# A change to a kernel

A Trainium2 kernel in Tile. Each change is traced through the code before it is run; then its result is given, and at the end why.

## The inputs

The reference program's inputs, by name, type and shape:

~~~text
x: float32 [32, 512, 64]
adj: float32 [512, 512]
L0_gnn_weight_self: float32 [64, 64]
L0_gnn_weight_neighbor: float32 [64, 64]
L0_gnn_bias: float32 [64]
L1_gnn_net_params: float32 [8192]
L2_gnn_W: float32 [64, 64]
L2_gnn_a: float32 [128]
L3_gnn_Wh: float32 [8, 64, 128]
L3_gnn_bh: float32 [8, 128]
L3_gnn_W_out: float32 [1024, 64]
L3_gnn_b_out: float32 [64]
~~~

## The kernel

This version passes the check below. Parts that the changes do not touch are left out, as marked.

~~~python
from contextlib import ExitStack
import concourse.bass as bass
import concourse.tile as tile
from concourse import mybir
from concourse.masks import make_identity
from concourse._compat import with_exitstack
F32 = mybir.dt.float32
AF = mybir.ActivationFunctionType
OP = mybir.AluOpType
AX = mybir.AxisListType
PSUM = bass.MemoryType.PSUM
P = 128
LN_EPS = 1e-5
GAT_NEG = -9000000000000000.0
FLOW_NEG = -1e16
BIG = 3.0e38
@with_exitstack
def fast_form(
    ctx: ExitStack,
    tc: tile.TileContext,
    x: bass.AP,
    adj: bass.AP,
# ... lines 23 to 34 left out
):
    nc = tc.nc
    B, N, F = x.shape
    C = N // P
    H, _, D = w_heads.shape
    G = min(8, B)
    NG = B // G
    F2 = 2 * F
    Q = P // 32
    const = ctx.enter_context(tc.tile_pool(name="const", bufs=1))
    xpool = ctx.enter_context(tc.tile_pool(name="xpool", bufs=1))
    tiny = ctx.enter_context(tc.tile_pool(name="tiny", bufs=4))
    ident = const.tile([P, P], F32, name="ident")
    make_identity(nc, ident)
    eps = const.tile([P, 1], F32, name="eps")
    nc.vector.memset(eps, LN_EPS)
    warm = tiny.tile([P, 1], F32, name="warm")
    nc.scalar.activation(warm, eps, AF.Sqrt)
    early = ctx.enter_context(tc.tile_pool(name="early", bufs=1))
    setup_ctx = ExitStack()
    setup = setup_ctx.enter_context(tc.tile_pool(name="setup", bufs=1))
    adj_p = setup.tile([P, C, C, P], F32, name="adj_p")
    adj_raw = setup.tile([P, C, N], F32, name="adj_raw", tag="raw")
    xs = [xpool.tile([P, G, C, F], F32, name=f"x{g}") for g in range(NG)]
    def load_x(g, k, step):
        nc.sync.dma_start(
            xs[g][:, k : k + step],
            x[g * G + k : g * G + k + step].rearrange("b (p c) f -> p b c f", c=C),
        )
# ... lines 64 to 66 left out
    def load_blockdiag(src, name):
        t = setup.tile([P, F2], F32, name=name)
        nc.vector.memset(t, 0.0)
        for k in range(2):
            nc.gpsimd.dma_start(t[k * F : (k + 1) * F, k * F : (k + 1) * F], src)
        return t
    ws2 = load_blockdiag(w_self, "ws2")
# ... lines 74 to 77 left out
    def load_row(src, name):
        t = setup.tile([P, F], F32, name=name)
        nc.gpsimd.dma_start(
            t, bass.AP(tensor=src.tensor, offset=src.offset, ap=[[0, P], [1, F]])
        )
        return t
    bias0_b = load_row(bias0, "bias0_b")
    a12 = const.tile([P, 2], F32, name="a12")
    b_out2 = const.tile([P, 1], F32, name="b_out2")
    wh_sb = const.tile([P, H, D], F32, name="wh_sb")
    for k in range(2):
        rows = slice(k * F, (k + 1) * F)
        nc.gpsimd.dma_start(a12[rows, :], a_gat.rearrange("(o f) -> f o", f=F))
        nc.gpsimd.dma_start(b_out2[rows, :], b_out.rearrange("(f o) -> f o", o=1))
        nc.sync.dma_start(wh_sb[rows], w_heads.rearrange("h f d -> f h d"))
    for k in range(4, G, 2):
# ... lines 94 to 96 left out
    wo_sb = const.tile([P, H, F], F32, name="wo_sb")
    nc.sync.dma_start(wo_sb, w_out.rearrange("(h d) f -> d h f", d=D))
    bh_raw = setup.tile([H, D], F32, name="bh_raw")
    nc.gpsimd.dma_start(bh_raw, b_heads)
    wgv = setup.tile([P, F + 1], F32, name="wgv")
    bh = const.tile([P, H], F32, name="bh")
    m2 = const.tile([P, H, F], F32, name="m2")
    bh01 = const.tile([P, H], F32, name="bh01")
    wa1 = setup.tile([P, P], F32, name="wa1")
    adj_t_ctx = ExitStack()
    adj_t_pool = adj_t_ctx.enter_context(tc.tile_pool(name="adjt", bufs=1))
    adj_t = adj_t_pool.tile([P, C, N], F32, name="adj_t")
    adj_f = adj_p.rearrange("p c k q -> p c (k q)")
    flow_neg = const.tile([P, C, N], F32, name="flow_neg")
    BC = B * C
    least = const.tile([P, BC + 1], F32, name="least")
    sound = const.tile([P, 2 + 2 * C], F32, name="sound")
    unsound = const.tile([1, 1], F32, name="unsound")
    least_out = const.tile([P, B // 2], F32, name="least_out")
    E_MAX = 5.0
    def masks():
        nc.vector.tensor_scalar(flow_neg, adj_f, 0.0, FLOW_NEG, op0=OP.is_equal, op1=OP.mult)
    root_d = const.tile([P, C], F32, name="root_d")
    urow = const.tile([P, N], F32, name="urow")
    def scales():
        own = tiny.tile([P, C], F32, name="own_edge")
# ... lines 123 to 130 left out
        root = tiny.tile([P, C], F32, name="root")
# ... lines 132 to 146 left out
    def judge_rows(c):
# ... lines 148 to 152 left out
        )
        nc.vector.tensor_tensor(t, t, adj_f[:, c], OP.subtract)
        nc.vector.scalar_tensor_tensor(t, t, -1.0, t, op0=OP.mult, op1=OP.max)
        nc.vector.scalar_tensor_tensor(
# ... lines 157 to 164 left out
    def halves(k):
        return slice(k * F, (k + 1) * F)
    def row_pair(name):
        return pairs_of[0].tile([P, 2, N], F32, name=name, tag="row")
    acc_of, pairs_of = [], []
    def acc(name, shape):
        return acc_of[0].tile(shape, F32, name=name, tag=acc_of[1])
    def judge():
        own = tiny.tile([P, 1], F32, name="own")
        nc.vector.tensor_reduce(own, sound, AX.X, OP.min)
        ps = acc("own_ps", [1, P])
        nc.tensor.transpose(ps, own, ident)
        nc.vector.tensor_reduce(unsound, ps, AX.X, OP.min)
        nc.vector.tensor_scalar(unsound, unsound, 0.0, None, op0=OP.is_equal)
    def order_adj():
        for c in range(C):
            (nc.vector.tensor_copy if c % 2 == 0 else nc.scalar.copy)(
                adj_p[:, c], adj_raw[:, c].rearrange("p (q k) -> p k q", k=C)
            )
    def transpose_adj(ps):
        for k in range(C):
            pt = ps.tile([P, N], F32, name="pt", tag="ps")
            for c in range(C):
                nc.tensor.transpose(pt[:, c * P : (c + 1) * P], adj_p[:, c, k, :], ident)
            nc.scalar.copy(adj_t[:, k, :], pt)
    def gat_weights():
# ... lines 191 to 196 left out
        wa = setup.tile([P, 2], F32, name="wa")
# ... lines 198 to 200 left out
        size = tiny.tile([P, 2], F32, name="size")
# ... lines 202 to 208 left out
    def flow_weights():
        whT = pairs_of[0].tile([P, H, 2, F], F32, name="whT", tag="row")
# ... lines 211 to 233 left out
    def pair_transpose(ps_pool, sb_tile, h, tag, evac, ps_tag="ps"):
        pt = ps_pool.tile([P, N], F32, name=f"{tag}_ps", tag=ps_tag)
        for c in range(C):
            nc.tensor.transpose(pt[:, c * P : (c + 1) * P], h[:, c], ident)
        t = sb_tile(tag)
        evac(t, pt)
        return t
    LATE = 7
    ROOM = 6
    tops = [const.tile([P, 32], F32, name=f"top{i}") for i in range(2)]
    for t in tops:
        nc.gpsimd.memset(t, 0.0)
    ones = const.tile([P, 32], F32, name="ones32")
    nc.gpsimd.memset(ones, 1.0)
    class Pair:
        def begin(self):
            self.p = {}
            self.top = tops[0]
            tops.append(tops.pop(0))
        def features(self, step):
            pass
        def make_hx(self):
            pass
        def make_g(self):
            pass
        def make_gs(self):
            pass
        def judge_product(self):
            pass
        def make_v(self):
            pass
        def y_pe(self):
            pass
        def y_act(self):
            pass
        def y_dve(self):
            pass
        def back(self):
            pass
        def back_dve(self):
            pass
        def back_pool(self):
            pass
        def store(self):
            pass
        def scores(self, r):
            g, x = self.terms()
            ps = ps_s.tile([P, 2, N], F32, name="s_ps", tag="s")
            self.s_ps[r] = ps
            for k in range(2):
                nc.tensor.matmul(
                    ps[:, k], lhsT=g[halves(k), r * P : (r + 1) * P], rhs=x[halves(k), :],
                    start=True, stop=True,
                )
        def maxima(self, r):
            if r == 0:
                self.begin()
            ps = self.s_ps.pop(r)
            self.p[r] = pbuf.tile([P, 2, N], F32, name="p_att")
            for k in range(2):
                at = k * C + r
                nc.vector.tensor_tensor_reduce(
                    out=self.p[r][:, k], in0=ps[:, k], in1=flow_neg[:, r], scale=-1.0,
                    scalar=BIG, op0=OP.add, op1=OP.min, accum_out=self.top[:, at : at + 1],
                )
        def spread_out(self):
            t = tiny.tile([P, 32], F32, name="top_t")
            nc.vector.transpose(t, self.top)
            self.top_row = dram.tile([2 * C, P], F32, name="top_row")
            for q in range(Q):
                nc.sync.dma_start(
                    self.top_row[:, q * 32 : (q + 1) * 32], t[q * 32 : q * 32 + 2 * C, :]
                )
        def spread_in(self):
            self.topb = wk.tile([P, 2, N], F32, name="topb")
            nc.sync.dma_start(
                self.topb.rearrange("p k n -> p (k n)"),
                self.top_row.rearrange("(o r) p -> o (r p)", o=1).to_broadcast([P, 2 * N]),
            )
        def shift(self, r):
            nc.gpsimd.tensor_tensor(self.p[r], self.p[r], self.topb, OP.subtract)
        def exps(self, r):
            to = self.p[r]
            if r % 2:
                to = self.joined = ps_s.tile([P, 2, N], F32, name="e_ps", tag="s")
            nc.scalar.activation(to, self.p[r], AF.Exp, scale=-1.0)
        def join(self, r):
            nc.vector.tensor_tensor(self.p[r], self.joined, self.p[r - 1], OP.add)
        def values(self, j):
            if j == 0:
                self.av = ps_v.tile([P, N], F32, name="av")
            for k in range(2):
                nc.tensor.matmul(
                    self.av[halves(k), :],
                    lhsT=self.v(k, j) if j % 2 else self.less_next(k, j),
                    rhs=self.p[j][:, k],
                    start=(j == 0), stop=(j == C - 1),
                )
        def totals(self):
            ps = ps_m.tile([P, N], F32, name="tot_ps", tag="m")
            for e in range(2):
                for k in range(2):
                    q = (2 * k + e) * 32
                    nc.tensor.matmul(
                        ps[q : q + 32, :], lhsT=ones, rhs=self.p[2 * e + 1][:, k],
                        start=True, stop=True,
                    )
            self.tot = wk.tile([P, N], F32, name="tot", bufs=1)
            self.parts = tiny.tile([P, 2, 8], F32, name="parts")
            nc.scalar.copy(self.tot, ps)
        def totals_out(self, e, queue):
            rows = self.tot.rearrange("(k e r) n -> k e r n", k=2, e=2)
            queue.dma_start(
                self.parts[:, e], rows[:, e, 0].rearrange("k (g i) -> k g i", i=8)
            )
        def recips(self):
            self.rec = tiny.tile([P, 8], F32, name="rec_flow")
            nc.vector.tensor_reduce(
                self.rec, self.parts.rearrange("p e i -> p i e"), AX.X, OP.add
            )
            nc.vector.reciprocal(self.rec, self.rec)
        def recips_out(self):
            self.rec_row = dram.tile([2, N], F32, name="rec_row")
            nc.sync.dma_start(
                self.rec_row.rearrange("k (g i) -> (k g) i", i=8), self.rec
            )
        def recips_in(self):
            self.recb = wk.tile([P, N], F32, name="recb")
            for k in range(2):
                nc.sync.dma_start(
                    self.recb[halves(k), :], self.rec_row[k : k + 1, :].to_broadcast([F, N])
                )
        def normalize(self):
            self.o = wk.tile([P, N], F32, name="o_att")
            nc.vector.tensor_tensor(self.o, self.av, self.recb, OP.mult)
    class Heads(Pair):
# ... lines 370 to 374 left out
        def __init__(self, b, i):
            self.b, self.i = b, i
            self.s_ps = {}
        def features(self, step):
            b = self.b
            if self.i:
                return
            mean, rstd = (t[:, b % 2] for t in flow_stats[b // 2])
            if step == 0:
                less = tiny.tile([P, C], F32, name="less")
                nc.scalar.mul(less, mean, -1.0)
                h = Heads.hn[b] = early.tile([P, C, F], F32, name="hn3", bufs=5)
                for c in range(C):
                    nc.scalar.activation(
                        h[:, c], xs[b // G][:, b % G, c], AF.Relu, bias=less[:, c : c + 1],
                        scale=1.0,
                    )
            elif step == 1:
                h = Heads.hn[b]
                for c in range(C):
                    nc.scalar.mul(h[:, c], h[:, c], rstd[:, c : c + 1])
            elif step == 2:
                h = Heads.hn[b]
                hs = Heads.hs[b] = early.tile([P, C, 2, F], F32, name="hs3", bufs=2)
                for c in range(C):
                    nc.scalar.mul(
                        hs[:, c], h[:, c, None].to_broadcast([P, 2, F]), root_d[:, c : c + 1]
                    )
                d = Heads.hd[b] = early.tile([P, C // 2, F], F32, name="hd3", bufs=5)
                nc.gpsimd.tensor_tensor(d, h[:, 0::2], h[:, 1::2], OP.subtract)
            else:
                nc.vector.tensor_reduce(
                    least[:, b * C : (b + 1) * C], Heads.hn[b], AX.X, OP.max
                )
        def make_hx(self):
            if self.i == 0:
                Heads.hx[self.b] = pair_transpose(
                    acc_of[0], lambda n: early.tile([P, N], F32, name=n, bufs=4),
                    Heads.hs.pop(self.b), "hx", nc.scalar.copy, acc_of[1],
                )
        def make_g(self):
# ... lines 416 to 432 left out
            for k in range(2):
                u = self.pair[k]
                u.g = early.tile([P, N], F32, name="g", bufs=3)
                nc.scalar.copy(u.g, pss[k])
        def y_pe(self):
            self.y = []
            for k in range(2):
                ps = ps_m.tile([P, N], F32, name="y_ps", tag="m")
                nc.tensor.matmul(
                    ps, lhsT=wh_sb[halves(k), 2 * self.i + k, :], rhs=self.o[halves(k), :],
                    start=True, stop=True,
                )
                self.y.append(ps)
        def y_act(self):
            self.cat = row_pair("cat")
            for k in range(2):
                h = 2 * self.i + k
                nc.scalar.activation(
                    self.cat[:, k], self.y[k], AF.Identity, bias=bh01[:, h : h + 1], scale=0.01
                )
                Heads.cat[self.b, h] = self.cat[:, k]
        def y_dve(self):
            for k in range(2):
                h = 2 * self.i + k
                nc.vector.scalar_tensor_tensor(
                    self.cat[:, k], self.y[k], bh[:, h : h + 1], self.cat[:, k],
                    op0=OP.add, op1=OP.max,
                )
        def terms(self):
            return self.g, self.x
        def v(self, k, j):
            return self.hnv[:, j, :]
        def less_next(self, k, j):
            return self.hdv[:, j // 2]
    class Out(Pair):
        def __init__(self, b):
            self.b = b
            self.s_ps = {}
        def product(self, h):
            if h == 0:
                self.gps = ps_g.tile([P, N], F32, name="gT_ps")
            for k in range(2):
                nc.tensor.matmul(
                    self.gps[halves(k), :], lhsT=wo_sb[:, h, :],
                    rhs=Heads.cat.pop((self.b + k, h)),
                    start=(h == 0), stop=(h == H - 1),
                )
        def keep_product(self):
            self.gT = wk.tile([P, N], F32, name="gT", bufs=LATE + 1)
            nc.scalar.copy(self.gT, self.gps)
        def make_v(self):
            ps = ps_m.tile([P, C, P], F32, name="gV_ps", tag="m")
            for c in range(C):
                nc.tensor.transpose(ps[:, c], self.gT[:, c * P : (c + 1) * P], ident)
            self.gV = wk.tile([P, C, P], F32, name="gV", bufs=1)
            nc.scalar.copy(self.gV, ps)
            self.gD = wk.tile([P, C // 2, P], F32, name="gD", bufs=1)
            nc.vector.tensor_tensor(
                self.gD, ps[:, 0::2], self.gV[:, 1::2], OP.subtract
            )
        def make_gs(self):
            self.gs = wk.tile([P, N], F32, name="gs")
            nc.gpsimd.tensor_tensor(self.gs, self.gT, urow, OP.mult)
        def judge_product(self):
            nc.vector.tensor_reduce(
                least_out[:, self.b // 2 : self.b // 2 + 1], self.gT, AX.X, OP.min,
                apply_absolute_value=True,
            )
        def terms(self):
            return self.gs, self.gs
        def v(self, k, j):
            return self.gV[:, j, halves(k)]
        def less_next(self, k, j):
            return self.gD[:, j // 2, halves(k)]
        def y_act(self):
            nc.scalar.activation(self.o, self.o, AF.Identity, bias=b_out2, scale=1.0)
        def back(self):
            self.ps = ps_m.tile([P, C, 2, F], F32, name="back_ps", tag="m")
            for c in range(C):
                nc.tensor.transpose(self.ps[:, c], self.o[:, c * P : (c + 1) * P], ident)
            y = row_pair("y")
            self.y, self.w = (
                y[:, k].rearrange("p (c k f) -> p c k f", k=2, c=C) for k in range(2)
            )
            nc.scalar.activation(self.w, self.ps, AF.Copy, bias=-1.0, scale=0.01)
        def back_dve(self):
            nc.vector.scalar_tensor_tensor(
                self.y, self.ps, -1.0, self.w, op0=OP.add, op1=OP.max
            )
        def back_pool(self):
            for k in range(2):
                nc.gpsimd.tensor_tensor(
                    self.y[:, :, k], self.y[:, :, k],
                    xs[self.b // G][:, self.b % G + k], OP.add,
                )
        def store(self):
            for k in range(2):
                nc.sync.dma_start(
                    out[self.b + k].rearrange("(p c) f -> p c f", c=C), self.y[:, :, k]
                )
    def any_zero():
        def across(src, rows, name):
            ps = ps_m.tile([P, P], F32, name=name, tag="m")
            n = src.shape[0]
            nc.tensor.transpose(ps[:rows, :n], src, ident[:n, :n])
            return ps[:rows, :n]
        own = tiny.tile([P, 1], F32, name="own")
        nc.vector.tensor_reduce(own, least, AX.X, OP.min)
        two = tiny.tile([1, 2], F32, name="two")
        nc.vector.tensor_reduce(two[:, 0:1], across(own, 1, "own_ps"), AX.X, OP.min)
        best = tiny.tile([B // 2, 2], F32, name="best")
        nc.vector.tensor_reduce(
            best,
            across(least_out, B // 2, "out_ps").rearrange("b (k f) -> b k f", k=2),
            AX.X, OP.max,
        )
        worst = tiny.tile([B // 2, 1], F32, name="worst")
        nc.vector.tensor_reduce(worst, best, AX.X, OP.min)
        nc.vector.tensor_reduce(
            two[:, 1:2], across(worst, 1, "worst_ps"), AX.X, OP.min
        )
        flag = tiny.tile([1, 1], F32, name="flag")
        nc.vector.tensor_reduce(flag, two, AX.X, OP.min)
        nc.vector.scalar_tensor_tensor(
            again, flag, 0.0, unsound, op0=OP.is_equal, op1=OP.max
        )
    def planned(units, products):
        class Nothing:
            def __getattr__(self, name):
                return lambda *args: None
        nothing = Nothing()
        def period(t):
            def unit(lag):
                return units[t - lag] if 0 <= t - lag < len(units) else nothing
            now, ahead = unit(0), unit(-1)
            for r in range(2, C):
                now.scores(r)
            unit(3).recips_in()
            unit(1).shift(0)
            unit(1).exps(0)
            unit(2).totals()
            unit(2).totals_out(1, nc.scalar)
            u, h = products.get(t - 1, (None, 0))
            if u and h == H - 1:
                u.keep_product()
            unit(1).shift(2)
            unit(1).exps(2)
            for r in range(2, C):
                now.maxima(r)
            now.spread_out()
            unit(2).totals_out(0, nc.sync)
            now.spread_in()
            for r in range(2):
                ahead.scores(r)
            unit(4).y_pe()
            unit(4).y_act()
            unit(3).normalize()
            for r in range(2):
                ahead.maxima(r)
            unit(4).back()
            unit(4).y_dve()
            unit(4).back_dve()
            unit(1).shift(1)
            unit(1).exps(1)
            for j in range(C):
                unit(2).values(j)
            u, h = products.get(t, (None, 0))
            if u:
                u.product(h)
            unit(2).recips()
            unit(2).recips_out()
            unit(1).join(1)
            unit(1).shift(3)
            unit(1).exps(3)
            unit(5).back_pool()
            unit(-2).make_gs()
            unit(5).store()
            unit(1).join(3)
            unit(-3).features(3)
            unit(-2).judge_product()
            unit(1).make_v()
            unit(-4).make_hx()
            unit(-2).make_g()
            for step in range(3):
                for lag, odd in ((step - 7, 0), (step - 11, 1)):
                    u = unit(lag)
                    if getattr(u, "i", None) == 0 and u.b % 2 == odd:
                        u.features(step)
            if t == len(units):
                any_zero()
        return period
    flow = []
    due = []
    products = {}
    late = []
    for b in range(0, B, 2):
        out_unit = Out(b)
        for i in range(H // 2):
            pair = [Heads(b + k, i) for k in range(2)]
            for k in range(2):
# ... lines 633 to 635 left out
                if k:
                    for e in range(2):
                        products[len(flow) + 3 + e] = out_unit, 2 * i + e
                if due and len(flow) >= due[0][0]:
                    v = due.pop(0)[1]
                    (flow if v.b < B - 2 - 2 * LATE else late).append(v)
        due.append((len(flow) + LATE, out_unit))
    flow += late + [due.pop()[1]]
    assert not due and len(late) == LATE
    flow_period = planned(flow, products)
    flow_stats = [None] * (B // 2)
    with (
        tc.tile_pool(name="pairs_a", bufs=H + 3) as pairs,
        tc.tile_pool(name="ln_a", bufs=3) as lnp,
        tc.tile_pool(name="h_a", bufs=6) as hap,
        tc.tile_pool(name="work_a", bufs=2) as work,
        tc.tile_pool(name="ps_a", bufs=4, space=PSUM) as ps_t,
        tc.tile_pool(name="ps_o", bufs=2, space=PSUM) as ps_o,
        tc.tile_pool(name="ps_g", bufs=2, space=PSUM) as ps_g,
    ):
        M = B // 2
        def pair_of(i):
            b = 2 * i
            return xs[b // G][:, b % G : b % G + 2]
        def centre(to, i):
            x4 = pair_of(i)
            mean = tiny.tile([P, 2, C], F32, name="mean", bufs=B // 2 + 12)
            nc.vector.tensor_reduce(mean, x4, AX.X, OP.add)
            nc.vector.tensor_scalar(mean, mean, 1.0 / F, None, op0=OP.mult)
            nc.vector.tensor_tensor(
                to, x4, mean[:, :, :, None].to_broadcast([P, 2, C, F]), OP.subtract
            )
            return mean
        class Norm:
            def __init__(self, i):
                self.i = i
            def a(self):
                self.h = hap.tile([P, C, 2, F], F32, name="hn")
                self.hv = self.h.rearrange("p c k f -> p k c f")
                centre(self.hv, self.i)
            def square(self):
                self.sq = lnp.tile([P, 2, C, F], F32, name="sq")
                nc.scalar.activation(self.sq, self.hv, AF.Square)
            def relu(self):
                for k in range(2):
                    nc.vector.scalar_tensor_tensor(
                        self.hv[:, k], self.hv[:, k], 0.0,
                        self.rstd[:, k, :, None].to_broadcast([P, C, F]),
                        op0=OP.max, op1=OP.mult,
                    )
        class Spread:
            def __init__(self):
                self.var = tiny.tile([P, 4, 2, C], F32, name="var")
                self.norms = []
            def add(self, n):
                nc.vector.tensor_reduce(self.var[:, len(self.norms)], n.sq, AX.X, OP.add)
                self.norms.append(n)
            def root(self):
                self.m = len(self.norms)
                if self.m:
                    self.std = tiny.tile([P, 4, 2, C], F32, name="std")
                    nc.scalar.activation(
                        self.std[:, : self.m], self.var[:, : self.m], AF.Sqrt,
                        bias=eps, scale=1.0 / F,
                    )
            def turn(self):
                if self.m:
                    rstd = tiny.tile([P, 4, 2, C], F32, name="rstd", bufs=B // 2 + 9)
                    nc.vector.reciprocal(rstd[:, : self.m], self.std[:, : self.m])
                    for j, n in enumerate(self.norms):
                        n.rstd = rstd[:, j]
        def neighbours(lhs):
            p = ps_t.tile([P, N], F32, name="nt_ps", tag="ps")
            for k in range(C):
                nc.tensor.matmul(
                    p, lhsT=lhs(k), rhs=adj_t[:, k, :], start=(k == 0), stop=(k == C - 1)
                )
            return p
        def copied(p, tag):
            t = work.tile([P, N], F32, name=tag, bufs=1 + (tag == "nt1b"))
            nc.scalar.copy(t, p)
            return t
        def flipped(h, tag):
            return pair_transpose(
                ps_t, lambda n: work.tile([P, N], F32, name=n, bufs=1), h, tag,
                nc.scalar.copy,
            )
        def project(terms, tag):
            p = ps_o.tile([P, C, 2, F], F32, name=tag, tag="po")
            for c in range(C):
                for i, (t, w) in enumerate(terms):
                    nc.tensor.matmul(
                        p[:, c],
                        lhsT=t[:, c * P : (c + 1) * P],
                        rhs=w,
                        start=(i == 0),
                        stop=(i == len(terms) - 1),
                    )
            return p
        class Gat:
            def __init__(self, i, h):
                self.i, self.h = i, h
            def flip(self):
                self.ht = flipped(self.h, "ht2")
            def prepare(self):
                self.wh_ps = [
                    ps_t.tile([P, C, F + 1], F32, name="wh_ps", tag="ps") for b in range(2)
# ... lines 743 to 750 left out
                e1 = ps_t.tile([P, N], F32, name="e1_ps", tag="ps")
# ... lines 752 to 756 left out
                self.v = work.tile([P, 2 * C, F + 1], F32, name="v")
                self.q = tiny.tile([P, 2 * C], F32, name="q")
# ... lines 759 to 765 left out
            def weigh(self):
                for b in range(2):
                    v = self.v[:, b * C : (b + 1) * C]
                    nc.vector.tensor_tensor(
                        v[:, :, :F], self.wh_ps[b][:, :, :F],
                        v[:, :, F:].to_broadcast([P, C, F]), OP.mult,
                    )
            def scores(self, part):
                self.s = getattr(self, "s", []) + [row_pair("s") for b in range(C // 2)]
                for b in range(part * C, (part + 1) * C):
                    nc.vector.scalar_tensor_tensor(
                        self.s[b // 2][:, b % 2], self.c, self.q[:, b : b + 1],
                        mask_t[b // C][:, b % C], op0=OP.max, op1=OP.mult,
                    )
            def values(self, rows=range(C)):
                if 0 in rows:
                    self.acc = [
                        ps_g.tile([P, C, F + 1], F32, name="acc") for k in range(2)
                    ]
                for r in rows:
                    for b in range(2 * C):
                        for k in range(2):
                            nc.tensor.matmul(
                                self.acc[k][:, r],
                                lhsT=self.s[b // 2][halves(k), b % 2, r * P : (r + 1) * P],
                                rhs=self.v[halves(k), b],
                                start=(b == 0), stop=(b == 2 * C - 1),
                            )
            def end(self):
                self.read()
                self.rest()
            def read(self):
                rec = tiny.tile([P, 2, C], F32, name="rec")
                self.sq = o = work.tile([P, 2, C, F], F32, name="o")
                for k in range(2):
                    nc.vector.reciprocal(rec[:, k], self.acc[k][:, :, F])
                    nc.vector.tensor_tensor(
                        o[:, k], self.acc[k][:, :, :F],
                        rec[:, k, :, None].to_broadcast([P, C, F]), OP.mult,
                    )
            def rest(self):
                o = self.sq
                e = row_pair("e")[:, 0].rearrange("p (k c f) -> p k c f", k=2, c=C)
                nc.scalar.activation(e, o, AF.Exp)
                x4 = pair_of(self.i)
                nc.vector.scalar_tensor_tensor(x4, o, 0.0, x4, op0=OP.max, op1=OP.add)
                nc.vector.scalar_tensor_tensor(x4, e, 1.0, x4, op0=OP.min, op1=OP.add)
                self.mean = centre(o, self.i)
                nc.scalar.activation(o, o, AF.Square)
                ended.append(self)
        n0, n1, n2, gat = {}, {}, {}, {}
        ended = []
        nt1b, z, po0 = {}, {}, {}
        def make(store, i):
            if 0 <= i < M:
                store[i] = Norm(i)
                return store[i]
        acc_of[:] = ps_t, "ps"
        pairs_of[:] = [pairs]
        def start():
            n = make(n0, 0)
            n.a()
            n.square()
            s = Spread()
            s.add(n)
            s.root()
            s.turn()
            n.relu()
            order_adj()
            transpose_adj(ps_t)
        def ends(i):
            po = project([(nt1b.pop(i), wl2[1])], "po1b")
            x4 = pair_of(i)
            for k in range(2):
                nc.vector.scalar_tensor_tensor(
                    x4[:, k], po[:, :, k, :], 0.0, x4[:, k], op0=OP.max, op1=OP.add
                )
        def middle(nt1):
            po = project([(nt1, wl2[0])], "po1a")
            z = work.tile([P, C, F2], F32, name="z", bufs=1)
            nc.scalar.activation(z, po.rearrange("p c b f -> p c (b f)"), AF.Relu)
            return z
        def slot(k, more):
            l0, l1 = 0 <= k < M, 0 <= k - 2 < M
            if l0:
                x2 = pair_of(k).rearrange("p k c f -> p (k c) f")
                nc.gpsimd.tensor_tensor(
                    x2, x2, bias0_b[:, None, :].to_broadcast([P, 2 * C, F]), OP.add
                )
# ... lines 855 to 923 left out
        def fill(n):
            p = ps_t.tile([P, N], F32, name="fill_ps", tag="ps")
            for i in range(n):
                nc.tensor.matmul(p, lhsT=ident, rhs=adj_t[:, 0, :], start=True, stop=True)
# ... lines 928 to 1003 left out
        mask_t = [
            setup.tile([P, C, N], F32, name=f"mask{b}", tag=("raw", "mask")[b])
            for b in range(2)
        ]
        def edges():
            for b in range(2):
                for k in range(2):
                    blocks = mask_t[b][:, k::2]
                    nc.vector.tensor_scalar(
                        blocks[halves(k)], adj_t[halves(k), b * C // 2 : (b + 1) * C // 2],
                        0.0, None, op0=OP.is_gt,
                    )
                    nc.sync.dma_start(blocks[halves(1 - k)], blocks[halves(k)])
# ... lines 1017 to 1039 left out
    pairs_of[:] = [ctx.enter_context(tc.tile_pool(name="pairs_b", bufs=H - 2))]
    pbuf = ctx.enter_context(tc.tile_pool(name="pbuf", bufs=4 * C - 2))
    wk = ctx.enter_context(tc.tile_pool(name="work_b", bufs=2))
    dram = ctx.enter_context(
        tc.tile_pool(name="dram", bufs=4, space=bass.MemoryType.DRAM)
    )
    ps_s = ctx.enter_context(tc.tile_pool(name="ps_s", bufs=2, space=PSUM))
    ps_m = ctx.enter_context(tc.tile_pool(name="ps_m", bufs=2, space=PSUM))
    ps_g = ctx.enter_context(tc.tile_pool(name="ps_g", bufs=1, space=PSUM))
    ps_v = ctx.enter_context(tc.tile_pool(name="ps_v", bufs=1, space=PSUM))
# ... lines 1050 to 1058 left out
    ):
        for k in range(-1, len(flow) + ROOM):
            flow_period(k)
@with_exitstack
# ... lines 1063 to 1078 left out
):
    nc = tc.nc
    B, N, F = x.shape
    C = N // P
    H, _, D = w_heads.shape
    G = min(8, B)
    NG = B // G
    F2 = 2 * F
    const = ctx.enter_context(tc.tile_pool(name="const", bufs=1))
    xpool = ctx.enter_context(tc.tile_pool(name="xpool", bufs=1))
    tiny = ctx.enter_context(tc.tile_pool(name="tiny", bufs=4))
    adj_p = const.tile([P, C, C, P], F32, name="adj_p")
    setup_ctx = ExitStack()
    setup = setup_ctx.enter_context(tc.tile_pool(name="setup", bufs=1))
    adj_raw = setup.tile([P, C, N], F32, name="adj_raw")
    nc.sync.dma_start(adj_raw, adj.rearrange("(p c) m -> p c m", c=C))
    xs = []
    for g in range(NG):
        xg = xpool.tile([P, G, C, F], F32, name=f"x{g}")
# ... lines 1098 to 1100 left out
    def load_blockdiag(src, name):
        t = const.tile([P, F2], F32, name=name)
        nc.vector.memset(t, 0.0)
        for k in range(2):
            nc.gpsimd.dma_start(t[k * F : (k + 1) * F, k * F : (k + 1) * F], src)
        return t
    ws2 = load_blockdiag(w_self, "ws2")
# ... lines 1108 to 1111 left out
    def load_row(src, name):
        t = const.tile([P, F], F32, name=name)
        nc.gpsimd.dma_start(
            t, bass.AP(tensor=src.tensor, offset=src.offset, ap=[[0, P], [1, F]])
        )
        return t
    bias0_b = load_row(bias0, "bias0_b")
    b_out_b = load_row(b_out, "b_out_b")
    a1 = const.tile([P, 2], F32, name="a1")
    nc.vector.memset(a1, 0.0)
    a2 = const.tile([P, 1], F32, name="a2")
    wh_sb = const.tile([P, H, D], F32, name="wh_sb")
    for k in range(2):
        rows = slice(k * F, (k + 1) * F)
        nc.gpsimd.dma_start(a1[rows, k : k + 1], a_gat[0:F].rearrange("(f o) -> f o", o=1))
        nc.gpsimd.dma_start(a2[rows, :], a_gat[F : 2 * F].rearrange("(f o) -> f o", o=1))
        nc.gpsimd.dma_start(wh_sb[rows], w_heads.rearrange("h f d -> f h d"))
    wo_sb = const.tile([P, H, F], F32, name="wo_sb")
    nc.gpsimd.dma_start(wo_sb, w_out.rearrange("(h d) f -> d h f", d=D))
    bh_raw = setup.tile([H, D], F32, name="bh_raw")
    nc.gpsimd.dma_start(bh_raw, b_heads)
    ident = const.tile([P, P], F32, name="ident")
    make_identity(nc, ident)
    eps = const.tile([P, 1], F32, name="eps")
    nc.vector.memset(eps, LN_EPS)
    a2b = const.tile([P, P], F32, name="a2b")
# ... lines 1138 to 1141 left out
    wgT2 = const.tile([P, F2], F32, name="wgT2")
    bh = const.tile([P, H], F32, name="bh")
    adj_t_ctx = ExitStack()
    adj_t_pool = adj_t_ctx.enter_context(tc.tile_pool(name="adjt", bufs=1))
    adj_t = adj_t_pool.tile([P, C, N], F32, name="adj_t")
    with tc.tile_pool(name="ps_setup", bufs=2, space=PSUM) as ps:
        for k in range(C):
            pt = ps.tile([P, N], F32, name="pt")
# ... lines 1150 to 1152 left out
        pw = ps.tile([P, N], F32, name="pt")
        nc.tensor.transpose(pw[:, :P], wg2, ident)
        nc.vector.tensor_copy(wgT2, pw[:, :P])
        pb = ps.tile([P, N], F32, name="pt")
        nc.tensor.transpose(pb[:, :H], bh_raw, ident[:H, :H])
        nc.vector.tensor_copy(bh, pb[:, :H])
    def stats(pool, g):
# ... lines 1160 to 1162 left out
        mean = tiny.tile([P, nb], F32, name="mean", bufs=NG + 1)
        nc.vector.tensor_reduce(mean, x3, AX.X, OP.add)
        nc.vector.tensor_scalar(mean, mean, 1.0 / F, None, op0=OP.mult)
        sq = pool.tile([P, nb, F], F32, name="sq")
        nc.vector.tensor_tensor(
            sq, x3, mean[:, :, None].to_broadcast([P, nb, F]), OP.subtract
        )
        nc.gpsimd.tensor_tensor(sq, sq, sq, OP.mult)
        var = tiny.tile([P, nb], F32, name="var")
        nc.vector.tensor_reduce(var, sq, AX.X, OP.add)
        std = tiny.tile([P, nb], F32, name="std")
        nc.scalar.activation(std, var, AF.Sqrt, bias=eps, scale=1.0 / F)
        rstd = tiny.tile([P, nb], F32, name="rstd", bufs=NG + 1)
        nc.vector.reciprocal(rstd, std)
        return mean, rstd
    def norm(pool, g, j, st):
        mean, rstd = st
        h = pool.tile([P, C, 2, F], F32, name="hn")
        for k in range(2):
            b = 2 * j + k
            cols = slice(b * C, (b + 1) * C)
            nc.vector.tensor_tensor(
                h[:, :, k, :], xs[g][:, b],
                mean[:, cols, None].to_broadcast([P, C, F]), OP.subtract,
            )
            nc.vector.scalar_tensor_tensor(
# ... lines 1189 to 1192 left out
    def pair_transpose(ps_pool, sb_pool, h, tag, evac):
        pt = ps_pool.tile([P, N], F32, name=f"{tag}_ps", tag="ps")
        for c in range(C):
            nc.tensor.transpose(pt[:, c * P : (c + 1) * P], h[:, c], ident)
        t = sb_pool.tile([P, N], F32, name=tag)
        evac(t, pt)
        return t
    gat_stats = []
    with (
        tc.tile_pool(name="ln_a", bufs=2) as lnp,
        tc.tile_pool(name="h_a", bufs=G // 2 + 2) as hap,
        tc.tile_pool(name="work_a", bufs=3) as wk,
        tc.tile_pool(name="ps_a", bufs=4, space=PSUM) as ps_t,
        tc.tile_pool(name="ps_o", bufs=4, space=PSUM) as ps_o,
    ):
        def neighbours(lhs, tag):
            p = ps_t.tile([P, N], F32, name=f"{tag}_ps", tag="ps")
            for k in range(C):
                nc.tensor.matmul(
                    p, lhsT=lhs(k), rhs=adj_t[:, k, :], start=(k == 0), stop=(k == C - 1)
                )
            t = wk.tile([P, N], F32, name=tag)
            nc.scalar.copy(t, p)
            return t
        def project(terms, tag):
            p = ps_o.tile([P, C, 2, F], F32, name=tag, tag="po")
            for c in range(C):
                for i, (t, w) in enumerate(terms):
                    nc.tensor.matmul(
                        p[:, c],
                        lhsT=t[:, c * P : (c + 1) * P],
                        rhs=w,
                        start=(i == 0),
                        stop=(i == len(terms) - 1),
                    )
            return p
        for g in range(NG):
            xg = xs[g]
            st = stats(lnp, g)
            hs = [norm(hap, g, j, st) for j in range(G // 2)]
            nc.gpsimd.tensor_tensor(
                xg.rearrange("p b c f -> p (b c) f"),
                xg.rearrange("p b c f -> p (b c) f"),
# ... lines 1236 to 1247 left out
            for j in range(G // 2):
                h = norm(hap, g, j, st)
                nt = neighbours(lambda k: h[:, k], "nt1")
                for i, w in enumerate(wl2):
                    po = project([(nt, w)], f"po1_{i}")
                    if i < len(wl2) - 1:
                        z = wk.tile([P, C, F2], F32, name="z")
# ... lines 1255 to 1264 left out
    soft = ctx.enter_context(tc.tile_pool(name="soft", bufs=2))
    wk = ctx.enter_context(tc.tile_pool(name="work_b", bufs=2))
    ps_s = ctx.enter_context(tc.tile_pool(name="ps_s", bufs=2, space=PSUM))
    ps_t = ctx.enter_context(tc.tile_pool(name="ps_t", bufs=2, space=PSUM))
    ps_v = ctx.enter_context(tc.tile_pool(name="ps_v", bufs=2, space=PSUM))
    ps_p = ctx.enter_context(tc.tile_pool(name="ps_p", bufs=2, space=PSUM))
    cap_ctx = ExitStack()
    cap_pool = cap_ctx.enter_context(tc.tile_pool(name="cap", bufs=1))
    cap = cap_pool.tile([P, C, N], F32, name="cap")
    adj_f = adj_p.rearrange("p c k q -> p c (k q)")
    nc.vector.tensor_scalar(cap, adj_f, 0.0, GAT_NEG, op0=OP.is_le, op1=OP.mult)
    for r in range(C):
        capb = soft.tile([P, N], F32, name="t_att")
        nc.vector.tensor_scalar(capb, adj_f[:, r], 0.0, BIG, op0=OP.is_gt, op1=OP.mult)
        nc.vector.tensor_tensor(cap[:, r], cap[:, r], capb, OP.add)
    class Unit:
        wide = False
        def begin(self):
            self.p = soft.tile([P, C, N], F32, name="p_att", bufs=3)
            self.sum = tiny.tile([P, C], F32, name="sum_att")
            self.negmax = tiny.tile([P, C], F32, name="negmax")
        def exp(self, r, logits, sign):
            nc.scalar.activation(
                self.p[:, r, :],
                logits,
                AF.Exp,
                bias=self.negmax[:, r : r + 1],
                scale=sign,
                accum_out=self.sum[:, r : r + 1],
            )
        def normalize(self):
            rec = tiny.tile([P, C], F32, name="rec")
            nc.vector.reciprocal(rec, self.sum)
            for r in range(C):
                nc.gpsimd.tensor_scalar(
                    self.p[:, r, :], self.p[:, r, :], rec[:, r : r + 1], 1.0,
                    op0=OP.mult, op1=OP.mult,
                )
        def transpose(self, j):
            if j == 0:
                self.pt = soft.tile([P, C, N], F32, name="pt_att")
            ps = ps_t.tile([P, N], F32, name="pt_ps")
            for r in range(C):
                nc.tensor.transpose(
                    ps[:, r * P : (r + 1) * P], self.p[:, r, j * P : (j + 1) * P], ident
                )
            nc.scalar.copy(self.pt[:, j, :], ps)
        def values(self, j):
            if self.wide:
                if j == 0:
                    self.av = ps_v.tile([P, N], F32, name="av", tag="av")
                nc.tensor.matmul(
                    self.av, lhsT=self.v(j), rhs=self.pt[:, j, :],
                    start=(j == 0), stop=(j == C - 1),
                )
            elif j == C - 1:
                self.av = ps_v.tile([P, C, F], F32, name="av_n", tag="av")
                for c in range(C):
                    for k in range(C):
                        nc.tensor.matmul(
                            self.av[:, c, :],
                            lhsT=self.pt[:, k, c * P : (c + 1) * P],
                            rhs=self.v(k),
                            start=(k == 0),
                            stop=(k == C - 1),
                        )
            if j == C - 1:
                self.end()
    def flow_rows(u, r, lhsT, rhs):
        ps = ps_s.tile([P, N], F32, name="s_ps")
        nc.tensor.matmul(ps, lhsT=lhsT, rhs=rhs, start=True, stop=True)
        s = soft.tile([P, N], F32, name="s_att")
        nc.vector.tensor_tensor(s, ps, adj_f[:, r, :], OP.mult)
        t = soft.tile([P, N], F32, name="t_att")
        nc.vector.tensor_scalar(t, s, 0.0, FLOW_NEG, op0=OP.is_equal, op1=OP.mult)
        ns = soft.tile([P, N], F32, name="ns_att")
# ... lines 1341 to 1345 left out
    class Gat(Unit):
        pair = {}
        def __init__(self, b):
            self.b = b
        def prep(self):
            b = self.b
            k = b % 2
            if k == 0:
                h = norm(wk, b // G, (b % G) // 2, gat_stats[b // G])
                ht = pair_transpose(ps_p, wk, h, "ht2", nc.vector.tensor_copy)
                pw = ps_p.tile([P, N], F32, name="wht_ps", tag="ps")
                nc.tensor.matmul(pw, lhsT=wgT2, rhs=ht, start=True, stop=True)
                wht = wk.tile([P, N], F32, name="wht")
                nc.vector.tensor_copy(wht, pw)
                pv = ps_p.tile([P, C, F2], F32, name="wh_ps", tag="ps")
# ... lines 1361 to 1365 left out
                wh = wk.tile([P, C, F2], F32, name="wh2")
                nc.scalar.copy(wh, pv)
                pe = ps_p.tile([P, C, 2], F32, name="e1_ps", tag="ps")
# ... lines 1369 to 1373 left out
                e1 = tiny.tile([P, C, 2], F32, name="e1")
# ... lines 1375 to 1379 left out
            pe2 = ps_p.tile([P, N], F32, name="e2_ps", tag="ps")
            nc.tensor.matmul(pe2, lhsT=a2b[rows, :], rhs=q["wht"][rows, :], start=True, stop=True)
            self.e2 = wk.tile([P, N], F32, name="e2")
            nc.scalar.copy(self.e2, pe2)
        def front(self, r):
            if r == 0:
                self.begin()
            e = soft.tile([P, N], F32, name="s_att")
            nc.vector.tensor_scalar(e, self.e2, self.e1[:, r, self.k : self.k + 1], None, op0=OP.add)
            l = soft.tile([P, N], F32, name="t_att")
            nc.vector.scalar_tensor_tensor(l, e, 0.2, e, op0=OP.mult, op1=OP.max)
            m = soft.tile([P, N], F32, name="ns_att")
            nc.vector.tensor_tensor(m, l, cap[:, r, :], OP.min)
            nc.vector.tensor_reduce(self.negmax[:, r : r + 1], m, AX.X, OP.max, negate=True)
            self.exp(r, m, 1.0)
        def v(self, j):
            return self.wh[:, j, self.k * F : (self.k + 1) * F]
        def end(self):
            av = self.av
            lo = wk.tile([P, C, F], F32, name="lo")
            nc.vector.tensor_scalar(lo, av, 0.0, None, op0=OP.min)
            nc.scalar.activation(lo, lo, AF.Exp)
            nc.vector.scalar_tensor_tensor(lo, lo, -1.0, av, op0=OP.add, op1=OP.max)
            xb = xs[self.b // G][:, self.b % G]
            nc.vector.tensor_tensor(xb, xb, lo, OP.add)
    class Head(Unit):
# ... lines 1406 to 1408 left out
        def __init__(self, b, h):
            self.b, self.h = b, h
        def prep(self):
# ... lines 1412 to 1423 left out
            pt = ps_p.tile([P, N], F32, name="hT_ps", tag="ps")
            nc.tensor.matmul(pt, lhsT=w, rhs=hx, start=True, stop=True)
            self.hT = wk.tile([P, N], F32, name="hT", bufs=3)
            nc.vector.tensor_copy(self.hT, pt)
            pv = ps_p.tile([P, C, D], F32, name="hV_ps", tag="ps")
# ... lines 1429 to 1432 left out
            self.hV = wk.tile([P, C, D], F32, name="hV", bufs=4)
            nc.scalar.copy(self.hV, pv)
        def front(self, r):
            if r == 0:
                self.begin()
            flow_rows(self, r, self.hT[:, r * P : (r + 1) * P], self.hT)
        def v(self, j):
            return self.hV[:, j, :]
        def end(self):
            o = wk.tile([P, N], F32, name="o_att")
            nc.scalar.activation(o, self.av, AF.Identity, bias=bh[:, self.h : self.h + 1])
            cat = wk.tile([P, N], F32, name="cat", bufs=H + 5)
            nc.vector.scalar_tensor_tensor(cat, o, 0.01, o, op0=OP.mult, op1=OP.max)
            Head.cat[self.b].append(cat)
    class Out(Unit):
        def __init__(self, b):
            self.b = b
        def prep(self):
            cat = Head.cat[self.b]
            pt = ps_p.tile([F, N], F32, name="g_ps", tag="ps")
# ... lines 1453 to 1456 left out
            self.gT = wk.tile([F, N], F32, name="gT")
            nc.vector.tensor_copy(self.gT, pt)
            pv = ps_p.tile([P, C, F], F32, name="gV_ps", tag="ps")
            for c in range(C):
                nc.tensor.transpose(pv[:, c], self.gT[:, c * P : (c + 1) * P], ident[:F, :F])
            self.gV = wk.tile([P, C, F], F32, name="gV")
            nc.scalar.copy(self.gV, pv)
        def front(self, r):
            if r == 0:
                self.begin()
            flow_rows(self, r, self.gT[:, r * P : (r + 1) * P], self.gT)
        def v(self, j):
            return self.gV[:, j, :]
        def end(self):
            o = wk.tile([P, C, F], F32, name="o_out")
            nc.vector.tensor_tensor(
                o, self.av, b_out_b[:, None, :].to_broadcast([P, C, F]), OP.add
            )
            nc.vector.scalar_tensor_tensor(o, o, 0.01, o, op0=OP.mult, op1=OP.max)
            xb = xs[self.b // G][:, self.b % G]
            nc.vector.tensor_tensor(xb, xb, o, OP.add)
            nc.sync.dma_start(out[self.b].rearrange("(p c) f -> p c f", c=C), xb)
    LAG = 3
    def run(units):
        units = units + [None] * 3
        units[0].prep()
        for k in range(len(units) * C):
            i, r = divmod(k, C)
            if units[i]:
                units[i].front(r)
                if r == C - 1:
                    units[i].normalize()
            for back, step in ((C + LAG, "transpose"), (C + LAG + 1, "values")):
                if k >= back:
                    u, j = divmod(k - back, C)
                    if units[u]:
                        getattr(units[u], step)(j)
            if r == 1 and i + 1 < len(units) and units[i + 1]:
                units[i + 1].prep()
    run([Gat(b) for b in range(B)])
    cap_ctx.close()
    with tc.tile_pool(name="ln_c", bufs=1) as lnp:
# ... lines 1499 to 1507 left out
def gnn_stack_kernel(tc: tile.TileContext, *args: bass.AP):
    nc = tc.nc
    with tc.tile_pool(name="flag", bufs=1) as pool:
        again = pool.tile([1, 1], mybir.dt.int32, name="again")
        fast_form(tc, *args, again)
        with tc.If(nc.values_load(again[0:1, 0:1])):
            general_form(tc, *args)
_INS = [
# ... lines 1516 to 1521 left out
def kernel(**inputs):
# ... lines 1523 to 1529 left out
    for name in _INS:
        a = _np.ascontiguousarray(inputs[name])
        arrays[f"in_{name}_dram"] = a
        args.append(
            nc.dram_tensor(
# ... lines 1535 to 1538 left out
    args.append(nc.dram_tensor("out_0_dram", shape, _mybir.dt.float32, kind="ExternalOutput").ap())
# ... lines 1540 to 1544 left out
~~~

## The check

Each version is built for the chip and then run in the instruction-level simulator with its race detector on. The run must end, and the outputs must be finite and agree with the reference within bounds. A version can fail by a data race, a semaphore race, a deadlock, NaN or inf, wrong values, a read of memory that it has not written, or a refusal by the build. The simulator fills memory that was never written with NaN and refuses most reads of bytes that still belong to an earlier tile. Tile gives a tile its slot at its first write; tiles of one tag take their slots in the order in which the code first writes them, while other ready work may be reordered; a deadlock over slots is found when the kernel is built.

## Change 1, to the kernel above

~~~diff
--- before.py
+++ after.py
@@ -264,6 +264,8 @@
             pass
         def y_pe(self):
             pass
+        def bias(self):
+            pass
         def y_act(self):
             pass
         def y_dve(self):
@@ -310,8 +312,8 @@
                 self.topb.rearrange("p k n -> p (k n)"),
                 self.top_row.rearrange("(o r) p -> o (r p)", o=1).to_broadcast([P, 2 * N]),
             )
-        def shift(self, r):
-            nc.gpsimd.tensor_tensor(self.p[r], self.p[r], self.topb, OP.subtract)
+        def shift(self, r, engine):
+            engine.tensor_tensor(self.p[r], self.p[r], self.topb, OP.subtract)
         def exps(self, r):
             to = self.p[r]
             if r % 2:
@@ -504,7 +506,7 @@
             return self.gV[:, j, halves(k)]
         def less_next(self, k, j):
             return self.gD[:, j // 2, halves(k)]
-        def y_act(self):
+        def bias(self):
             nc.scalar.activation(self.o, self.o, AF.Identity, bias=b_out2, scale=1.0)
         def back(self):
             self.ps = ps_m.tile([P, C, 2, F], F32, name="back_ps", tag="m")
@@ -568,15 +570,19 @@
             for r in range(2, C):
                 now.scores(r)
             unit(3).recips_in()
-            unit(1).shift(0)
-            unit(1).exps(0)
+            unit(6).store()
+            unit(4).bias()
+            if t != 1:
+                unit(1).shift(0, nc.gpsimd)
+                unit(1).exps(0)
             unit(2).totals()
             unit(2).totals_out(1, nc.scalar)
             u, h = products.get(t - 1, (None, 0))
             if u and h == H - 1:
                 u.keep_product()
-            unit(1).shift(2)
-            unit(1).exps(2)
+            if t != 1:
+                unit(1).shift(2, nc.gpsimd)
+                unit(1).exps(2)
             for r in range(2, C):
                 now.maxima(r)
             now.spread_out()
@@ -589,11 +595,16 @@
             unit(3).normalize()
             for r in range(2):
                 ahead.maxima(r)
+            if t == 1:
+                for r in (0, 2, 1, 3):
+                    unit(1).shift(r, nc.vector)
+                    unit(1).exps(r)
             unit(4).back()
             unit(4).y_dve()
             unit(4).back_dve()
-            unit(1).shift(1)
-            unit(1).exps(1)
+            if t != 1:
+                unit(1).shift(1, nc.gpsimd)
+                unit(1).exps(1)
             for j in range(C):
                 unit(2).values(j)
             u, h = products.get(t, (None, 0))
@@ -602,11 +613,11 @@
             unit(2).recips()
             unit(2).recips_out()
             unit(1).join(1)
-            unit(1).shift(3)
-            unit(1).exps(3)
+            if t != 1:
+                unit(1).shift(3, nc.gpsimd)
+                unit(1).exps(3)
             unit(5).back_pool()
             unit(-2).make_gs()
-            unit(5).store()
             unit(1).join(3)
             unit(-3).features(3)
             unit(-2).judge_product()
@@ -618,7 +629,7 @@
                     u = unit(lag)
                     if getattr(u, "i", None) == 0 and u.b % 2 == odd:
                         u.features(step)
-            if t == len(units):
+            if t == len(units) + 1:
                 any_zero()
         return period
     flow = []
~~~

### Trace

1. The diff, in order.
 - `Pair.bias` is added as an empty method.
 - `shift` gains an `engine`. It touches `self.p[r]` (`pbuf`) and `self.topb` (`wk`).
 - `Out.y_act` is renamed `Out.bias`. It touches `self.o` in place, and `b_out2`.
 - At the head of the period, `unit(6).store()` and `unit(4).bias()` are added, and shift and exps 0 are guarded by `t != 1`.
 - Shift and exps 2 get the same guard.
 - After `ahead.maxima`, a block for `t == 1` runs `for r in (0, 2, 1, 3)` with shift on `nc.vector` and then `exps(r)`. It touches `p[0..3]` and two `e_ps` tiles of tag "s" in `ps_s`.
 - Shifts and exps 1 and 3 are guarded, and `unit(5).store()` is removed.
 - `any_zero` moves to `t == len(units) + 1`.

2. Does every unit still get its store? The loop is `for k in range(-1, len(flow) + ROOM)` with `ROOM = 6`, so the last t is len + 5. There `unit(6)` is index len - 1, the last unit. The first real store of index 0 falls at t = 6. No unit is dropped.

3. Does the later store hold a "row" slot across another allocation? The `y` tile is first written in `back()` at period t (lag 4), and `back_pool` follows at t + 1. The old store stood just after `back_pool`, late in t + 1. The new one opens t + 2, ahead of that period's `unit(4).y_act()` and `unit(4).back()`, the only first writers of row tiles printed in the period. Between the two places stand `make_gs`, joins, features, `make_v`, `make_hx` and `make_g`. Their printed parts never write a row tile; part of `make_g` is left out. The row count at each printed allocation is unchanged. The store also reads `self.y` after the Pool adds in `back_pool` have been issued, and Tile puts a semaphore on that dependency.

4. Is the bias still applied once, after normalize and before back? `unit(3).normalize()` at t writes `o_att`. `unit(4).bias()` at t + 1 updates it, and `unit(4).back()` in the same period transposes it. For an `Out`, `y_act` is now `Pair.y_act`, which does nothing, so there is no double bias. For `Heads`, `bias` does nothing and `y_act` stays. `o_att` has two slots: at t + 1 the new `normalize` takes one while the older `o` is still needed, so two are live. The ACT instruction reads and writes SBUF with a [P,1] bias, which is legal.

5. `any_zero` at len + 1 lies before the last t, len + 5. It reads `least`, `least_out` and `unsound`. The last `judge_product` has lag -2 and the last `features(3)` lag -3, so both come much earlier. Its `ps_m` tiles are each read straight after their transpose. `again` is still written before the `tc.If`.

6. Is the Vector shift at t = 1 legal? `tensor_tensor` takes `self.p[r]` and `self.topb`, both SBUF tiles of 128 partitions starting at partition 0, F32. The two inputs start in one quadrant, so the hang which the Trainium skill describes under "Two Vector instructions with no wait between them" has no first instruction here. `units[0].topb` was written by `spread_in` at t = 0. `units[1]` takes the second `topb` slot at t = 1, and the next is wanted only at t = 2, after these shifts. `p[0..3]` of `units[0]` come from `maxima(0)` and `maxima(1)` at t = -1 and from `maxima(2)` and `maxima(3)` at t = 0. All are written.

7. Slots of tag "s" at t = 1: `scores(2)` and `scores(3)` of `units[1]` are read by `now.maxima`, then `scores(0)` and `scores(1)` of `units[2]` are read by `ahead.maxima`. All these readers precede the new block. Two `e_ps` tiles then take the two slots, one from `exps(1)` and one from `exps(3)`. Next in the tag is `scores(2)` at t = 2, which needs a release. The joins that give it come earlier in the code and need nothing later. No wait cycle appears.

8. What does each join read? The code of `exps` is `to = self.joined = ps_s.tile(...)` for odd r, and `join` is `tensor_tensor(self.p[r], self.joined, self.p[r - 1], OP.add)`. There is one attribute `joined` for both odd rows.
 - A middle trip, t = 10: `exps(1)` binds tile A, `join(1)` reads A, `exps(3)` binds tile B, `join(3)` reads B. The results are e1 + e0 and e3 + e2.
 - t = 1: the block runs r = 0 (p[0] = e0), r = 2 (p[2] = e2), r = 1 (`joined` = A = e1) and r = 3 (`joined` = B = e3). Only afterwards comes `unit(1).join(1)`, and it reads B.

9. Is something between the block and `join(1)` able to rebind A? `back`, `y_dve`, `back_dve`, `values` of unit(2), `product`, `recips` and `recips_out` do not touch `joined`. The guarded `exps(1)` and `exps(3)` are skipped at t = 1. So `p[1]` = e3 + e0, while `join(3)` still gives `p[3]` = e3 + e2. Tile A is never read.

10. Where does it go? At t = 2 `unit(2)` is `units[0]`. `totals` sums `p[1]` and `p[3]`, giving e0 + e2 + 2·e3 in place of e0 + e1 + e2 + e3. `values` multiplies `p[0]` by `less_next` (h0 - h1) and `p[1]` by h1, a scheme that needs p[1] = e0 + e1. It now gives e0·h0 + e3·h1 for that pair. The mask of block 3 is applied to the features of block 1. `units[0]` is batch 0, heads 0 and 1 (`Heads(b + k, i)`), so `cat` and then the output of batch 0 change. Nothing later recomputes them, unless the general form runs, and its flag reads none of these probabilities.

11. Could it be inf first? That needs e0 + e2 + 2·e3 to be zero in some column, with all its weight in block 1. With a spread adjacency the other blocks keep positive terms. It is possible on extreme scores, but not certain.

12. Is there a race in `join(1)` reading B? It is a tracked read after ACT wrote B; `join(3)` reads B too, and the slot is released after both. All is ordered, merely the wrong tile.

13. Weighing: the stores, the bias, the slots and the engine change hold. The fault certain on every schedule is that both odd `exps` run before `join(1)` at t = 1, which overwrites `self.joined`. The forecast is finite but wrong attention for batch 0, heads 0 and 1; a zero total giving inf ranks behind it, and an error small enough to hide under the bounds is the remaining doubt.

Verdict before the run: it gives wrong values (chance of passing: 4 in 100).

### Result

The version produced NaN or inf.

~~~text
NonfiniteError: rec_flow_4178 has 134 nonfinite elements, 13.0859375%
~~~

## Trying a fix

Steps 8 to 11 found it. `rec_flow_4178` is a [128, 8] tile, so 134 of 1024 elements is the printed 13.0859375%. These are reciprocals of totals that lost e1, the zero total which step 11 held possible.

~~~diff
--- before.py
+++ after.py
@@ -249,4 +249,5 @@
         def begin(self):
             self.p = {}
+            self.joined = {}
             self.top = tops[0]
             tops.append(tops.pop(0))
@@ -318,8 +319,8 @@
             to = self.p[r]
             if r % 2:
-                to = self.joined = ps_s.tile([P, 2, N], F32, name="e_ps", tag="s")
+                to = self.joined[r] = ps_s.tile([P, 2, N], F32, name="e_ps", tag="s")
             nc.scalar.activation(to, self.p[r], AF.Exp, scale=-1.0)
         def join(self, r):
-            nc.vector.tensor_tensor(self.p[r], self.joined, self.p[r - 1], OP.add)
+            nc.vector.tensor_tensor(self.p[r], self.joined.pop(r), self.p[r - 1], OP.add)
         def values(self, j):
             if j == 0:
~~~

Each odd row now keeps its own tile, so `join(1)` adds e1 to e0 and `join(3)` adds e3 to e2, and each column total again includes every block. At t = 1 two `e_ps` tiles live together in the two slots of tag "s"; no other tile of that tag is written before the joins release them, so no deadlock is expected. The remaining risk is a second fault in the moved store or bias, or in left-out lines. Chance of passing: 90 in 100.

The patched version passed the check.

The run confirms that the patch cures the fault: each join now reads its own row's tile, and the check ends without inf. It adds no order and gives up nothing of the change; the `t == 1` block keeps its four Vector shifts and its exponentials in their changed places. The run does not print the totals, so the tie of the 134 elements to zero totals stays likely. The patched version was not run on a chip.

## Why change 1 failed

The deciding rule comes from the code: a Python attribute names its last binding when the consumer is emitted. Before the change each `exps` of an odd row was followed by its `join` before the next odd `exps`, so one name sufficed. Tile orders the accesses it is given; it cannot tell that the tile is the wrong one. A chip would compute the same wrong sums; not run.

The trace in hindsight. Steps 8 to 10 reached the cause; steps 11 and 13 ranked the symptom wrongly. Step 11 assumed "With a spread adjacency the other blocks keep positive terms", without any printed input behind it. In the code `self.top` takes each row's extreme over all `N` columns, which `spread_in` hands to the column of the same index (the masked scores being taken as symmetric), `flow_neg` uses `FLOW_NEG`, and `AF.Exp` follows. Only the maximum's own term is then sure to survive. Dropping block 1 removes that guarantee wherever the maximum lies there, and the next use is a reciprocal. The check also stops at inf on the way, before any output comparison.

Step 10 is false where it says of the general form's flag that it "reads none of these probabilities". They reach `o`, `cat`, `product`, `gT`, and through `judge_product` the `least_out` that `any_zero` reads. The sums for `p[1]` in step 9 and for the totals and the values in step 10 hold on recount. Step 2 is loose in "The first real store of index 0": `units[0]` is a `Heads`, whose printed `store` is the empty one of `Pair`; its count of periods holds. Step 3 lists wrongly what lies between the two stores: `make_gs` and `join(1)` stand before the old store, and `judge_product`, in its period `any_zero`, and the next period's `now.scores` and `unit(3).recips_in()` are missing from the list; none of these writes a row tile in its printed lines, so the conclusion holds. Step 7 credits the joins with releasing both `e_ps` slots, but by step 9 no join reads tile A, whose release waits only for its own `exps(1)`; there is still no wait cycle. The trace named no second fault, and the pass of the patched version showed none.

To carry over. When a reordered schedule runs two producers that bind the same attribute, check which binding each later consumer reads. If a softmax term is lost, ask whether the maximum's own term can be the one missing before its total is inverted.
